# A change to a kernel

A Trainium2 kernel in Tile for eight cores. Each change is traced through the code before it is run; then its result is given, and at the end why.

## The reference

~~~python
import numpy as np
import jax
import jax.numpy as jnp
def _softmax(x, axis=-1):
    return jax.nn.softmax(x, axis=axis)
def _gelu(x):
    return jax.nn.gelu(x, approximate=True)
def _silu(x):
    return jax.nn.silu(x)
def _sigmoid(x):
    return jax.nn.sigmoid(x)
def _layernorm(x, axis=-1, eps=1e-05):
    m = jnp.mean(x, axis=axis, keepdims=True)
    v = jnp.var(x, axis=axis, keepdims=True)
    return (x - m) / jnp.sqrt(v + eps)
def _scatter_add(tgt, idx, src, axis=0):
    return tgt.at[idx].add(src)
def _segment_sum(src, seg, n):
    return jax.ops.segment_sum(src, seg, n)
kernel_name = 'mk_sandwich_d1_jaxref_r8_9dc564'
def setup_float32(seed: int=0):
    np.random.seed(seed)
    _w = jnp.asarray
    def _L0_attn_setup():
        import jax, jax.numpy as jnp
        import numpy as np
        D_MODEL = 128
        NHEAD = 16
        D_K = D_MODEL // NHEAD
        MAX_REL = 128
        key = jax.random.key(0)
        ks = jax.random.split(key, 6)
        B, S = (4, 256)
        s = 1.0 / np.sqrt(D_MODEL)
        x = jax.random.normal(ks[0], (B, S, D_MODEL), dtype=jnp.float32)
        W_qkv = jax.random.normal(ks[1], (D_MODEL, 3 * D_MODEL), dtype=jnp.float32) * s
        b_qkv = jnp.zeros((3 * D_MODEL,), dtype=jnp.float32)
        W_out = jax.random.normal(ks[2], (D_MODEL, D_MODEL), dtype=jnp.float32) * s
        b_out = jnp.zeros((D_MODEL,), dtype=jnp.float32)
        rel_bias = jax.random.normal(ks[3], (2 * MAX_REL + 1, NHEAD), dtype=jnp.float32) * 0.02
        return {'x': x, 'W_qkv': W_qkv, 'b_qkv': b_qkv, 'W_out': W_out, 'b_out': b_out, 'rel_bias': rel_bias}
    _L0_attn_in = _L0_attn_setup()
    def _L0_ffn_setup():
        import jax, jax.numpy as jnp
        import numpy as np
        D_IN, D_HID = (128, 512)
        def _ternary(key, shape):
            return jax.random.randint(key, shape, -1, 2).astype(jnp.float32)
        def _tlin(x, w, s):
            return jnp.einsum('bsi,oi->bso', x, w) * s
        key = jax.random.key(0)
        ks = jax.random.split(key, 12)
        inv = lambda fan: 1.0 / np.sqrt(fan).astype(np.float32)
        return {'x': jax.random.normal(ks[0], (4, 256, D_IN), dtype=jnp.float32), 'w1_w': _ternary(ks[1], (D_HID, D_IN)), 'w1_s': jax.random.uniform(ks[2], (D_HID,), dtype=jnp.float32) * inv(D_IN), 'w2_w': _ternary(ks[3], (D_HID, D_IN)), 'w2_s': jax.random.uniform(ks[4], (D_HID,), dtype=jnp.float32) * inv(D_IN), 'h1_w': _ternary(ks[5], (D_HID, D_HID)), 'h1_s': jax.random.uniform(ks[6], (D_HID,), dtype=jnp.float32) * inv(D_HID), 'h2_w': _ternary(ks[7], (D_HID, D_HID)), 'h2_s': jax.random.uniform(ks[8], (D_HID,), dtype=jnp.float32) * inv(D_HID), 'w3_w': _ternary(ks[9], (D_IN, D_HID)), 'w3_s': jax.random.uniform(ks[10], (D_IN,), dtype=jnp.float32) * inv(D_HID)}
    _L0_ffn_in = _L0_ffn_setup()
    _d = {'L0_attn_x': _L0_attn_in['x'], 'L0_attn_W_qkv': _L0_attn_in['W_qkv'], 'L0_attn_b_qkv': _L0_attn_in['b_qkv'], 'L0_attn_W_out': _L0_attn_in['W_out'], 'L0_attn_b_out': _L0_attn_in['b_out'], 'L0_attn_rel_bias': _L0_attn_in['rel_bias'], 'L0_ffn_w1_w': _L0_ffn_in['w1_w'], 'L0_ffn_w1_s': _L0_ffn_in['w1_s'], 'L0_ffn_w2_w': _L0_ffn_in['w2_w'], 'L0_ffn_w2_s': _L0_ffn_in['w2_s'], 'L0_ffn_h1_w': _L0_ffn_in['h1_w'], 'L0_ffn_h1_s': _L0_ffn_in['h1_s'], 'L0_ffn_h2_w': _L0_ffn_in['h2_w'], 'L0_ffn_h2_s': _L0_ffn_in['h2_s'], 'L0_ffn_w3_w': _L0_ffn_in['w3_w'], 'L0_ffn_w3_s': _L0_ffn_in['w3_s']}
    _x0 = _d['L0_attn_x']
    _d['L0_attn_x'] = jax.random.normal(jax.random.fold_in(jax.random.key(0), 1), (8, 256, 128), dtype=_x0.dtype)
    del _x0
    return _d
def reference_float32(L0_attn_x, L0_attn_W_qkv, L0_attn_b_qkv, L0_attn_W_out, L0_attn_b_out, L0_attn_rel_bias, L0_ffn_w1_w, L0_ffn_w1_s, L0_ffn_w2_w, L0_ffn_w2_s, L0_ffn_h1_w, L0_ffn_h1_s, L0_ffn_h2_w, L0_ffn_h2_s, L0_ffn_w3_w, L0_ffn_w3_s):
    def _L0_attn_ref(x, W_qkv, b_qkv, W_out, b_out, rel_bias):
        import jax, jax.numpy as jnp
        import numpy as np
        D_MODEL = 128
        NHEAD = 16
        D_K = D_MODEL // NHEAD
        MAX_REL = 128
        B, S, D = x.shape
        qkv = x @ W_qkv + b_qkv
        qkv = qkv.reshape(B, S, 3, NHEAD, D_K)
        q, k, v = (qkv[:, :, 0], qkv[:, :, 1], qkv[:, :, 2])
        scores = jnp.einsum('bihd,bjhd->bhij', q, k) / jnp.sqrt(jnp.float32(D_K))
        idxs = jnp.arange(S)
        rel = jnp.clip(idxs[:, None] - idxs[None, :] + MAX_REL, 0, 2 * MAX_REL)
        bias = rel_bias[rel]
        scores = scores + jnp.transpose(bias, (2, 0, 1))[None]
        attn = jax.nn.softmax(scores, axis=-1)
        out = jnp.einsum('bhij,bjhd->bihd', attn, v).reshape(B, S, D)
        return out @ W_out + b_out
    def _L0_ffn_ref(x, w1_w, w1_s, w2_w, w2_s, h1_w, h1_s, h2_w, h2_s, w3_w, w3_s):
        import jax, jax.numpy as jnp
        import numpy as np
        D_IN, D_HID = (128, 512)
        def _ternary(key, shape):
            return jax.random.randint(key, shape, -1, 2).astype(jnp.float32)
        def _tlin(x, w, s):
            return jnp.einsum('bsi,oi->bso', x, w) * s
        h = jax.nn.silu(_tlin(x, w1_w, w1_s)) * _tlin(x, w2_w, w2_s)
        h = jax.nn.gelu(_tlin(h, h1_w, h1_s), approximate=False)
        h = jax.nn.gelu(_tlin(h, h2_w, h2_s), approximate=False)
        return _tlin(h, w3_w, w3_s)
    x = L0_attn_x
    x = x + _layernorm(_L0_attn_ref(_layernorm(x, axis=-1), L0_attn_W_qkv, L0_attn_b_qkv, L0_attn_W_out, L0_attn_b_out, L0_attn_rel_bias), axis=-1)
    x = x + _layernorm(_L0_ffn_ref(_layernorm(x, axis=-1), L0_ffn_w1_w, L0_ffn_w1_s, L0_ffn_w2_w, L0_ffn_w2_s, L0_ffn_h1_w, L0_ffn_h1_s, L0_ffn_h2_w, L0_ffn_h2_s, L0_ffn_w3_w, L0_ffn_w3_s), axis=-1)
    return x
_drawn_inputs = setup_float32
def setup_float32(seed=0):
    import zlib
    import numpy as np
    out = dict(_drawn_inputs(seed))
    spreads = {'L0_attn_b_qkv': (0.0, 0.1), 'L0_attn_b_out': (0.0, 0.1)}
    factors = {'L0_attn_rel_bias': 7.081}
    for name, (base, spread) in spreads.items():
        noise = np.random.default_rng([zlib.crc32(name.encode()), seed]).standard_normal(out[name].shape)
        drawn = base * np.exp(spread * noise) if base else spread * noise
        out[name] = jnp.asarray(drawn.astype(out[name].dtype))
    for name, factor in factors.items():
        out[name] = (out[name] * factor).astype(out[name].dtype)
    return out
def setup_inputs():
    return {k: jnp.asarray(v).astype(jnp.bfloat16) for k, v in setup_float32(0).items()}
def reference(**inputs):
    out = reference_float32(**{k: v.astype(jnp.float32) for k, v in inputs.items()})
    return jax.tree.map(lambda v: v.astype(jnp.bfloat16), out)
~~~

## The kernel

This version passes the check below.

~~~python
import math
from contextlib import ExitStack
from concourse import mybir
import concourse.bass as bass
ACT = mybir.ActivationFunctionType
ALU = mybir.AluOpType
AX = mybir.AxisListType
BF = mybir.dt.bfloat16
F32 = mybir.dt.float32
def input_shard_spec():
    return {"L0_attn_x": (("core_a", "core_b", "hbm"), None, None)}
def kernel(tc, ins, outs):
    nc = tc.nc
    out = outs[0]
    x = ins["L0_attn_x"][0]
    P = 128
    EPS = 1e-5
    with ExitStack() as es:
        cp = es.enter_context(tc.sbuf_pool(name="const", bufs=1))
        wk = es.enter_context(tc.sbuf_pool(name="work", bufs=2))
        pp = es.enter_context(tc.sbuf_pool(name="probs", bufs=8))
        ps_o = es.enter_context(tc.psum_pool(name="ps_o", bufs=1))
        ps_m = es.enter_context(tc.psum_pool(name="ps_m", bufs=2))
        ps_w = es.enter_context(tc.psum_pool(name="ps_w", bufs=1))
        es_s = ExitStack()
        ps_s = es_s.enter_context(tc.psum_pool(name="ps_s", bufs=2))
        dp = es.enter_context(tc.tile_pool(name="dram", bufs=1, space=bass.MemoryType.DRAM))
        def masked(t):
            return t.rearrange("p (a w) -> p a w", w=136)[:, :, 0:P].rearrange("p a (g q) -> p a g q", q=32)[:, :, :, 0:8]
        def loads():
            nc.sync.dma_start(out=x_sb[:], in_=x.rearrange("(h p) d -> p h d", p=P))
            rb = ins["L0_attn_rel_bias"]
            nc.scalar.dma_start(out=rb4[:], in_=bass.AP(tensor=rb[0:P, :].tensor, offset=0, ap=[[16, P], [43 * 16, 4], [1, 16]]))
            nc.sync.dma_start(out=wqkv[:], in_=ins["L0_attn_W_qkv"][:, :])
            nc.sync.dma_start(out=bqr[0:1, :], in_=ins["L0_attn_b_qkv"].rearrange("(o d) -> o d", o=1))
            for nm in ("w2_s", "w1_s"):
                nc.sync.dma_start(out=scl[nm][:], in_=ins["L0_ffn_" + nm].rearrange("(p c) -> p c", c=4))
            nc.sync.dma_start(out=w1n[:], in_=ins["L0_ffn_w1_w"].rearrange("(p c) i -> p c i", c=4))
            nc.sync.dma_start(out=w2n[:], in_=ins["L0_ffn_w2_w"].rearrange("(p c) i -> p c i", c=4))
            nc.sync.dma_start(out=wo[:], in_=ins["L0_attn_W_out"][:, :])
        def loads2():
            G.dma_start(out=bo[0:1, :], in_=ins["L0_attn_b_out"].rearrange("(o d) -> o d", o=1))
            with nc.allow_non_contiguous_dma(reason="scale column"):
                G.dma_start(out=s3[:], in_=ins["L0_ffn_w3_s"].rearrange("(p o) -> p o", o=1))
            for nm in ("h1_s", "h2_s"):
                G.dma_start(out=scl[nm][:], in_=ins["L0_ffn_" + nm].rearrange("(p c) -> p c", c=4))
        def ct(shape, dt, nm):
            return cp.tile(shape, dt, name=nm)
        ones = ct([P, 2 * P], BF, "ones")
        ident = ct([P, P], BF, "ident")
        e127 = ct([P, P], BF, "e127")
        sel0 = ct([P, P], BF, "sel0")
        mhalf = ct([P, 2], F32, "mhalf")
        dz = ct([P, 512], BF, "dz")
        warm = ct([P, 2], F32, "warm")
        x_sb = ct([P, 2, P], BF, "x_sb")
        rbc = ct([P, 4, 16], BF, "rbc")
        rb4 = ct([P, 4, 16], BF, "rb4")
        wqkv = ct([P, 3 * P], BF, "wqkv")
        bqr = ct([P, 3 * P], BF, "bqr")
        bqm = ct([P, 544], BF, "bqm")
        w1n = ct([P, 4, P], BF, "w1n")
        w2n = ct([P, 4, P], BF, "w2n")
        h1n = ct([P, 4, 512], BF, "h1n")
        h2n = ct([P, 4, 512], BF, "h2n")
        w3n = ct([P, 512], BF, "w3n")
        wo = ct([P, P], BF, "wo")
        bo = ct([P, P], BF, "bo")
        s3 = ct([P, 1], BF, "s3")
        scl = {nm: ct([P, 4], BF, "sc_" + nm) for nm in ("w1_s", "w2_s", "h1_s", "h2_s")}
        sf = {nm: ct([P, 4], F32, "sf_" + nm) for nm in ("w1_s", "w2_s", "h1_s", "h2_s")}
        ext_sb = ct([16, 512], BF, "ext_sb")
        ext_d = dp.tile([16, 512], BF, name="ext_d")
        raw_d = dp.tile([16, 512], BF, name="raw_d")
        tb = [ct([P, 8, 258], BF, f"tb{g}") for g in range(2)]
        st = ct([P, 2, 6], F32, "st")
        mv = ct([P, 2, 2], F32, "mv")
        ve0 = ct([P, 2], F32, "ve0")
        wqm = ct([P, 544], BF, "wqm")
        xc = ct([P, 2, P], F32, "xc")
        hn = ct([P, 2, P], BF, "hn")
        hTj = ct([P, 2, 2, 64], BF, "hTj")
        qm = [ct([P, 4, P], BF, f"qm{h}") for h in range(2)]
        kT = ct([P, 2, P], BF, "kT")
        vext = ct([P, 2, 16, 9], BF, "vext")
        w1T = ct([P, 4, P], BF, "w1T")
        w2T = ct([P, 4, P], BF, "w2T")
        h1T = ct([P, 4, 4, P], BF, "h1T")
        h2T = ct([P, 4, 4, P], BF, "h2T")
        w3T = ct([P, 4, P], BF, "w3T")
        dgs = {nm: ct([P, 4, P], BF, "dg_" + nm) for nm in ("w1_s", "w2_s")}
        dg3 = ct([P, P], BF, "dg3")
        icent = ct([P, P], BF, "icent")
        woc = ct([P, P], BF, "woc")
        boc = ct([P, P], BF, "boc")
        mo = ct([P, 2], F32, "mo")
        mo2 = ct([P, 2], F32, "mo2")
        hTjf = hTj[:].rearrange("p j r s -> p j (r s)")
        V, S, T, G = nc.vector, nc.scalar, nc.tensor, nc.gpsimd
        cur = {"wk": wk}
        def pow_rs(ve, n, tagn):
            rs = cur["wk"].tile([P, n], F32, name="rs", tag="rs" + tagn)
            G.tensor_tensor(out=rs[:], in0=ve, in1=mhalf[:, 0:n], op=ALU.pow)
            return rs
        def diag(eng, nm, c):
            eng.tensor_scalar(out=dgs[nm][:, c, :], in0=ident[:], scalar1=sf[nm][:, c:c + 1], scalar2=None, op0=ALU.mult)
        def keep_warm(tile_, n, w=512):
            for c in range(0, n * w, P):
                T.matmul(tile_[:, c % w:c % w + P], ones[:, 0:P], dz[:, 0:P], start=True, stop=True)
        def small_w(wn, nm, pst):
            for c in range(4):
                T.matmul(pst[:, c, :], wn[:, c, :], dgs[nm][:, c, :], start=True, stop=True)
        def big_w(wn, c2, pool, tag):
            pst = pool.tile([P, 2, 4, P], BF, name="wt_ps", tag=tag)
            for c in range(2):
                for e in range(4):
                    T.transpose(pst[:, c, e, :], wn[:, 2 * c2 + c, :].rearrange("p (q e) -> p e q", e=4)[:, e, :], ident[:])
            return pst
        def big_ev(eng, pst, wT, c2):
            dst = wT[:, 2 * c2:2 * c2 + 2, :, :]
            eng.copy(out=dst, in_=pst[:]) if eng is S else eng.tensor_copy(out=dst, in_=pst[:])
        def attn_scores(half, gp, J):
            s_ps = s0_ps if (half, gp, J) == (0, 0, 0) else ps_s.tile([P, 2, 4, P], F32, name="s_ps", tag="s")
            for g2 in range(2):
                g = 2 * gp + g2
                rows = slice(32 * g, 32 * g + 32)
                T.matmul(s_ps[:, g2, :, :].rearrange("p a i -> p (a i)"), kT[rows, J, :], qm[half][rows, :, :].rearrange("p a i -> p (a i)"), start=True, stop=True)
            return s_ps
        def attn_exp(s_ps):
            pe_ = pp.tile([P, 8, P], BF, name="pexp", tag="pexp")
            S.activation(pe_[:], s_ps[:].rearrange("p g a i -> p (g a) i"), ACT.Exp, scale=1.0 / math.sqrt(8.0))
            return pe_
        def attn_mul(half, gp, J, pe_, parts=1):
            pm = pp.tile([P, 8, P], BF, name="pmul", tag="pmul")
            u0 = P * half - 2 * J + 2
            w = 8 // parts
            for k in range(parts):
                V.tensor_tensor(out=pm[:, k * w:k * w + w, :], in0=pe_[:, k * w:k * w + w, :], in1=tb[gp][:, k * w:k * w + w, u0:u0 + P], op=ALU.mult)
            return pm
        def attn_av(half, gp, pms):
            for hh in range(8):
                h = 8 * gp + hh
                for J in range(2):
                    T.matmul(o_all[:, half, h, :], pms[J][:, hh, :], vext[:, J, h, :], start=(J == 0), stop=(J == 1))
        chk = ct([P, 128], BF, "chk")
        cjunk = ct([1, 128], F32, "cjunk")
        n_f = ct([1, 1], F32, "n_f")
        n_i = ct([1, 1], mybir.dt.int32, "n_i")
        def in_range(src, n, lo, hi, dst):
            ge = wk.tile([P, n], F32, name="ge", tag=f"ge{n}")
            le = wk.tile([P, n], F32, name="le", tag=f"le{n}")
            G.tensor_scalar(out=ge[:], in0=src, scalar1=lo, scalar2=None, op0=ALU.is_ge)
            G.tensor_scalar(out=le[:], in0=src, scalar1=hi, scalar2=None, op0=ALU.is_le)
            G.tensor_tensor(out=dst, in0=ge[:], in1=le[:], op=ALU.mult)
        rdens = ct([P, 32], F32, "rdens")
        def check():
            V.scalar_tensor_tensor(out=chk[:, 0:32], in0=rdens[:], scalar=1e-30, in1=rdens[:], op0=ALU.max, op1=ALU.is_equal)
            V.scalar_tensor_tensor(out=chk[:, 32:64], in0=rdens[:], scalar=1e20, in1=rdens[:], op0=ALU.min, op1=ALU.is_equal)
        def check_ext():
            in_range(rb4[:].rearrange("p k h -> p (k h)"), 64, -20.0, 20.0, chk[:, 64:128])
        def check_all():
            n_ps = ps_o.tile([P, 128], F32, name="n_ps", tag="o")
            T.matmul(n_ps[0:1, :], ones[:, 0:1], chk[:], start=True, stop=True)
            S.activation(cjunk[:], n_ps[0:1, :], ACT.Copy, accum_out=n_f[:])
            S.copy(out=n_i[:], in_=n_f[:])
        class Tail:
            def __init__(self, half):
                self.half = half
                self.split = 1 + half
            def ps(self, shape, dt, nm):
                pool, tag = self.pool
                return pool.tile(shape, dt, name=nm, tag=tag)
            def sm(self, n, nm):
                return cur["wk"].tile([P, n], F32, name=nm)
            def onorm(self):
                o_ps = o_all[:, self.half, :, :]
                rden = rdens[:, 16 * self.half:16 * self.half + 16]
                V.reciprocal(out=rden, in_=o_ps[:, :, 8])
                on = cur["wk"].tile([P, 16, 8], BF, name="on")
                V.tensor_tensor(out=on[:], in0=o_ps[:, :, 0:8], in1=rden.unsqueeze(2).to_broadcast([P, 16, 8]), op=ALU.mult)
                self.otr(on[:])
            def otr(self, on):
                self.ot_ps = self.ps([P, P], BF, "ot_ps")
                T.transpose(self.ot_ps[:], on.rearrange("p h d -> p (h d)"), ident[:])
            def yproj(self, eng=V):
                oT = cur["wk"].tile([P, P], BF, name="oT")
                if eng is S:
                    S.copy(out=oT[:], in_=self.ot_ps[:])
                else:
                    V.tensor_copy(out=oT[:], in_=self.ot_ps[:])
                self.y_ps = self.ps([P, P], F32, "y_ps")
                T.matmul(self.y_ps[:], ones[:, 0:P], boc[:], start=True, stop=False)
                T.matmul(self.y_ps[:], oT[:], woc[:], start=False, stop=True)
            def bn(self):
                self.st1 = self.sm(6, "st1")
                V.bn_stats(out=self.st1[:], in_=self.y_ps[:])
            def aggr(self):
                self.mv1 = self.sm(2, "mv1")
                V.bn_aggr(out=self.mv1[:], in_=self.st1[:])
            def rs1(self):
                ve1 = self.sm(1, "ve1")
                V.tensor_scalar(out=ve1[:], in0=self.mv1[:, 1:2], scalar1=EPS, scalar2=None, op0=ALU.add)
                self.r1 = pow_rs(ve1[:], 1, "1")
            def cov(self):
                xy = cur["wk"].tile([P, P], F32, name="xy")
                self.cov2 = self.sm(1, "cov2")
                V.scalar_tensor_tensor(out=xy[:], in0=self.y_ps[:], scalar=2.0 / P, in1=xc[:, self.half, :], op0=ALU.mult, op1=ALU.mult, accum_out=self.cov2[:])
            def rs2a(self):
                self.t1 = self.sm(1, "t1")
                V.scalar_tensor_tensor(out=self.t1[:], in0=self.r1[:], scalar=self.mv1[:, 1:2], in1=self.cov2[:], op0=ALU.mult, op1=ALU.add)
            def rs2b(self):
                ve2 = self.sm(1, "ve2")
                V.scalar_tensor_tensor(out=ve2[:], in0=self.t1[:], scalar=self.r1[:], in1=ve0[:, self.half:self.half + 1], op0=ALU.mult, op1=ALU.add)
                self.r2 = pow_rs(ve2[:], 1, "2")
            def res1(self):
                self.x1c = cur["wk"].tile([P, P], F32, name="x1c")
                V.scalar_tensor_tensor(out=self.x1c[:], in0=self.y_ps[:], scalar=self.r1[:], in1=xc[:, self.half, :], op0=ALU.mult, op1=ALU.add)
            def h2n(self, eng=V):
                h2 = cur["wk"].tile([P, P], BF, name="h2")
                if eng is S:
                    S.activation(h2[:], self.x1c[:], ACT.Identity, scale=self.r2[:])
                else:
                    V.tensor_scalar(out=h2[:], in0=self.x1c[:], scalar1=self.r2[:], scalar2=None, op0=ALU.mult)
                self.h2_ps = self.ps([P, P], BF, "h2_ps")
                T.transpose(self.h2_ps[:], h2[:], ident[:])
            def h2c(self, eng=V):
                self.h2t = cur["wk"].tile([P, P], BF, name="h2t")
                if eng is S:
                    S.copy(out=self.h2t[:], in_=self.h2_ps[:])
                else:
                    V.tensor_copy(out=self.h2t[:], in_=self.h2_ps[:])
            def x1f(self, dst=None):
                self.x1 = dst or cur["wk"].tile([P, P], F32, name="x1")
                G.tensor_scalar(out=self.x1[:], in0=self.x1c[:], scalar1=mv[:, self.half, 0:1], scalar2=None, op0=ALU.add)
            def z(self, k):
                if k == 0:
                    self.zs = []
                    self.gg = cur["wk"].tile([P, 4, P], BF, name="gg")
                    self.z2 = cur["wk"].tile([P, 4, P], BF, name="z2")
                    self.f0 = cur["wk"].tile([P, 4, P], BF, name="f0")
                    self.th = cur["wk"].tile([P, 4, P], F32, name="th")
                    self.f = [self.f0[:, c, :] for c in range(4)]
                    self.nf = []
                w = (w1T, w2T)[k]
                n = self.split if k == 0 else 1
                for b in range(n):
                    z = self.ps([P, 4 // n, P], F32, "z")
                    for c in range(4 // n):
                        T.matmul(z[:, c, :], w[:, b * (4 // n) + c, :], self.h2t[:], start=True, stop=True)
                    self.zs.append(z)
            def zpart(self, k):
                return self.zs[k][:] if self.split == 2 else self.zs[0][:, 2 * k:2 * k + 2, :]
            def tanh(self):
                if self.split == 2:
                    for k in range(2):
                        S.activation(self.th[:, 2 * k:2 * k + 2, :], self.zs[k][:], ACT.Tanh, scale=0.5)
                else:
                    S.activation(self.th[:], self.zs[0][:], ACT.Tanh, scale=0.5)
            def cz(self):
                S.copy(out=self.z2[:], in_=self.zs[-1][:])
            def glu(self, k):
                sl = slice(2 * k, 2 * k + 2)
                V.scalar_tensor_tensor(out=self.gg[:, sl, :], in0=self.th[:, sl, :], scalar=1.0, in1=self.zpart(k), op0=ALU.add, op1=ALU.mult)
            def fm(self, k):
                sl = slice(2 * k, 2 * k + 2)
                V.tensor_tensor(out=self.f0[:, sl, :], in0=self.gg[:, sl, :], in1=self.z2[:, sl, :], op=ALU.mult)
            def hid(self, c, wT, sname, dst=None):
                pool, tag = self.hpool[c]
                zp = pool.tile([P, P], F32, name="zh", tag=tag)
                for e in range(4):
                    T.matmul(zp[:], wT[:, c, e, :], self.f[e], start=(e == 0), stop=(e == 3))
                g = dst[c] if dst else cur["wk"].tile([P, P], BF, name="fh", tag=f"fh{sname}{c}")
                self.gt = getattr(self, "gt", [])[-3:] + [g]
                S.activation(g[:], zp[:], ACT.Gelu, scale=sf[sname][:, c:c + 1])
                self.nf.append(g[:])
                if c == 3:
                    self.f, self.nf = self.nf, []
            def fin1(self):
                self.f_ps = self.ps([P, P], F32, "f_ps")
                for e in range(4):
                    T.matmul(self.f_ps[:], self.f[e], w3T[:, e, :], start=(e == 0), stop=(e == 3))
                st3 = self.sm(6, "st3")
                mv3 = self.sm(2, "mv3")
                V.bn_stats(out=st3[:], in_=self.f_ps[:])
                V.bn_aggr(out=mv3[:], in_=st3[:])
                ve3 = self.sm(1, "ve3")
                V.tensor_scalar(out=ve3[:], in0=mv3[:, 1:2], scalar1=EPS, scalar2=None, op0=ALU.add)
                self.r3 = pow_rs(ve3[:], 1, "3")
            def fin2(self, dst=None):
                yo = dst or cur["wk"].tile([P, P], BF, name="yo")
                V.scalar_tensor_tensor(out=yo[:], in0=self.f_ps[:], scalar=self.r3[:], in1=self.x1[:], op0=ALU.mult, op1=ALU.add)
                return yo
        def shifted():
            with tc.sbuf_pool(name="shift", bufs=1) as sp, tc.sbuf_pool(name="shiftw", bufs=2) as sw:
                cur["wk"] = sw
                raw_ps = ps_m.tile([16, 512], F32, name="raw_ps", tag="mm")
                ext_mm(raw_ps, rb4)
                raw_sb = sp.tile([16, 512], BF, name="raw_sb")
                V.tensor_copy(out=raw_sb[:], in_=raw_ps[:])
                nc.sync.dma_start(out=raw_d[:], in_=raw_sb[:])
                fbs = []
                bp = sp.tile([P, 2, 16, 4, 64], BF, name="bp")
                qb = sp.tile([P, 2, 4, P], BF, name="qb")
                on = sp.tile([P, 2, 16, 8], BF, name="on_s")
                for half in range(2):
                    V.tensor_copy(out=qb[:, half, :, :], in_=qm[half][:])
                    bt = sw.tile([P, 16, 4 * 64], BF, name="bt")
                    src = raw_d[:, :]
                    nc.sync.dma_start(out=bt[:], in_=bass.AP(tensor=src.tensor, offset=src.offset + P * half, ap=[[1, P], [512, 16], [1, 256]]))
                    for q in range(4):
                        V.tensor_copy(out=bp[:, half, :, q, :], in_=bt[:].rearrange("p h (s q) -> p h q s", q=4)[:, :, 3 - q, :])
                with tc.For_i(0, 2, 1, hint_engines=()) as hi:
                    qh = sw.tile([P, 4, P], BF, name="qh")
                    V.tensor_copy(out=qh[:].rearrange("p a i -> p (a i)"), in_=qb[:, bass.ds(hi, 1), :, :].rearrange("p o a i -> p (o a i)"))
                    for g in range(4):
                        rows = slice(32 * g, 32 * g + 32)
                        st_ = sw.tile([P, 4, 2, P], F32, name="st_")
                        for b in range(2):
                            sj = ps_t.tile([P, 2, 2, P], F32, name="sj", tag="t")
                            for a2 in range(2):
                                T.matmul(sj[:, a2, :, :].rearrange("p j k -> p (j k)"), qh[rows, 2 * b + a2, :], kT[rows, :, :].rearrange("p j k -> p (j k)"), start=True, stop=True)
                            h0 = 4 * g + 2 * b
                            for a2 in range(2):
                                V.scalar_tensor_tensor(out=st_[:, 2 * b + a2, :, :].rearrange("p j k -> p (j k)"), in0=sj[:, a2, :, :].rearrange("p j k -> p (j k)"), scalar=1.0 / math.sqrt(8.0), in1=bp[:, bass.ds(hi, 1), h0 + a2, :, :].rearrange("p o q s -> p (o q s)"), op0=ALU.mult, op1=ALU.add)
                        sf_ = st_[:].rearrange("p a j k -> p a (j k)")
                        mx = sw.tile([P, 4], F32, name="mx")
                        V.tensor_reduce(out=mx[:], in_=sf_, axis=AX.X, op=ALU.max)
                        V.tensor_tensor(out=sf_, in0=sf_, in1=mx[:].unsqueeze(2).to_broadcast([P, 4, 2 * P]), op=ALU.subtract)
                        pr = sw.tile([P, 4, 2, P], BF, name="pr")
                        S.activation(pr[:], st_[:], ACT.Exp)
                        pt_ps = ps_m.tile([P, 4, 2, P], BF, name="pt_ps", tag="mm")
                        for a in range(4):
                            for J in range(2):
                                T.transpose(pt_ps[:, a, J, :], pr[:, a, J, :], ident[:])
                        pt = sw.tile([P, 4, 2, P], BF, name="pt")
                        V.tensor_copy(out=pt[:], in_=pt_ps[:])
                        ov = ps_w.tile([P, 4, 9], F32, name="ov", tag="w")
                        for a in range(4):
                            for J in range(2):
                                T.matmul(ov[:, a, :], pt[:, a, J, :], vext[:, J, 4 * g + a, :], start=(J == 0), stop=(J == 1))
                        rd = sw.tile([P, 4], F32, name="rd")
                        V.reciprocal(out=rd[:], in_=ov[:, :, 8])
                        V.tensor_tensor(out=on[:, bass.ds(hi, 1), 4 * g:4 * g + 4, :].rearrange("p o h d -> p (o h) d"), in0=ov[:, :, 0:8], in1=rd[:].unsqueeze(2).to_broadcast([P, 4, 8]), op=ALU.mult)
                for half in range(2):
                    fb = Tail(half)
                    fb.pool, fb.hpool = (ps_t, "t"), [(ps_t, "t")] * 4
                    fb.otr(on[:, half, :, :])
                    for step in (fb.yproj, fb.bn, fb.aggr, fb.rs1, fb.cov, fb.rs2a, fb.rs2b, fb.res1, fb.h2n, fb.h2c):
                        step()
                    fb.x1f((t0, t1)[half].x1)
                    fb.z(0)
                    fb.tanh()
                    fb.z(1)
                    fb.cz()
                    for k in range(2):
                        fb.glu(k)
                    if half:
                        fb.f0 = t1.f0
                    for k in range(2):
                        fb.fm(k)
                    if half == 0:
                        for c in range(4):
                            fb.hid(c, h1T, "h1_s", t0.gt)
                S.activation(warm[:], mhalf[:], ACT.Gelu)
                cur["wk"] = wk
        region = ExitStack()
        region.enter_context(tc.manual_schedule())
        V.memset(ones[:], 1.0)
        G.affine_select(out=ident[:], in_=ones[:, 0:P], pattern=[[-1, P]], compare_op=ALU.is_equal, fill=0.0, base=0, channel_multiplier=1)
        V.memset(dz[:], 0.0)
        dm0 = ps_m.tile([P, 512], F32, name="dm0", tag="mm")
        keep_warm(dm0, 5)
        V.memset(bqr[:], 0.0)
        V.memset(bqm[:], 0.0)
        V.memset(bo[:], 0.0)
        loads()
        V.memset(sel0[:], 0.0)
        V.memset(sel0[0:1, :], 1.0)
        V.memset(mhalf[:], -0.5)
        G.affine_select(out=e127[:], in_=ones[:, 0:P], pattern=[[0, P]], compare_op=ALU.is_equal, fill=0.0, base=-127, channel_multiplier=1)
        S.activation(warm[:], mhalf[:], ACT.Exp)
        V.memset(wqm[:], 0.0)
        V.memset(vext[:], 1.0)
        ext_ps = ps_w.tile([16, 512], F32, name="ext_ps", tag="w")
        def ext_mm(dst, rb):
            T.matmul(dst[:, 0:127], rb[:, 0, :], sel0[:, 0:127], start=True, stop=True)
            T.matmul(dst[:, 127:255], rb[:, 0, :], ident[:], start=True, stop=True)
            T.matmul(dst[:, 255:256], rb[:, 2, :], ident[:, 42:43], start=True, stop=True)
            T.matmul(dst[:, 256:384], rb[:, 3, :], ident[:], start=True, stop=True)
            T.matmul(dst[:, 384:512], rb[:, 3, :], e127[:], start=True, stop=True)
        V.tensor_scalar(out=rbc[:], in0=rb4[:], scalar1=-20.0, scalar2=20.0, op0=ALU.max, op1=ALU.min)
        ext_mm(ext_ps, rbc)
        S.activation(ext_sb[:], ext_ps[:], ACT.Exp)
        keep_warm(dm0, 3, 384)
        S.dma_start(out=ext_d[:], in_=ext_sb[:])
        S.dma_start(out=h1n[:], in_=ins["L0_ffn_h1_w"].rearrange("(p c) i -> p c i", c=4))
        for g in range(2):
            for r in range(2):
                src = ext_d[8 * g:8 * g + 8, :]
                ap = bass.AP(tensor=src.tensor, offset=src.offset + 1 - r, ap=[[4, 64], [512, 8], [1, 258]])
                nc.sync.dma_start(out=tb[g][64 * r:64 * r + 64, :, :], in_=ap)
        nc.sync.dma_start(out=h2n[:], in_=ins["L0_ffn_h2_w"].rearrange("(p c) i -> p c i", c=4))
        nc.sync.dma_start(out=w3n[:], in_=ins["L0_ffn_w3_w"][:, :])
        for h in range(2):
            V.bn_stats(out=st[:, h, :], in_=x_sb[:, h, :])
        for h in range(2):
            V.bn_aggr(out=mv[:, h, :], in_=st[:, h, :])
        V.tensor_scalar(out=ve0[:], in0=mv[:, :, 1], scalar1=EPS, scalar2=None, op0=ALU.add)
        rs0 = pow_rs(ve0[:], 2, "0")
        V.tensor_copy(out=masked(wqm[:]), in_=wqkv[:, 0:P].rearrange("p (g a r) -> p a g r", g=4, a=4))
        G.tensor_copy(out=sf["w1_s"][:], in_=scl["w1_s"][:])
        for c in range(4):
            diag(G, "w1_s", c)
        loads2()
        V.tensor_scalar(out=sf["w2_s"][:], in0=scl["w2_s"][:], scalar1=0.5, scalar2=None, op0=ALU.mult)
        for c in range(2):
            diag(V, "w2_s", c)
        V.tensor_copy(out=masked(bqm[0:1, :]), in_=bqr[0:1, 0:P].rearrange("p (g a r) -> p a g r", g=4, a=4))
        ht_ps = [ps_m.tile([P, P], BF, name="ht_ps", tag="mm") for _ in range(2)]
        for h in range(2):
            V.tensor_scalar(out=hn[:, h, :], in0=x_sb[:, h, :], scalar1=mv[:, h, 0:1], scalar2=rs0[:, h:h + 1], op0=ALU.subtract, op1=ALU.mult)
            T.transpose(ht_ps[h][:], hn[:, h, :], ident[:])
        for c in range(2, 4):
            diag(V, "w2_s", c)
        def ht_ev(h):
            src = ht_ps[h][:].rearrange("p (s j r) -> p j r s", j=2, r=2)[:, :, :, ::-1]
            dst = hTj[:, :, :, 32 - 32 * h:64 - 32 * h]
            if h == 0:
                S.copy(out=dst, in_=src)
            else:
                V.tensor_copy(out=dst, in_=src)
        ht_ev(0)
        ht_ev(1)
        q0_ps = ps_o.tile([P, 4, P], F32, name="q0_ps", tag="o")
        k_ps = ps_w.tile([P, 2 * P], F32, name="k_ps", tag="w")
        s0_ps = ps_s.tile([P, 2, 4, P], F32, name="s_ps", tag="s")
        q1_s = ps_s.tile([P, 2, 4, P], F32, name="q1_s", tag="s")
        q_ps = [q0_ps[:], q1_s[:, 0, :, :]]
        def q_mm(h):
            rhs = hTj[:, :, :, 32 - 32 * h:64 - 32 * h][:, :, :, ::-1].rearrange("p j r s -> p s j r")
            for a in range(4):
                T.matmul(q_ps[h][:, a, :], wqm[:, a * P:a * P + P], rhs, start=True, stop=False)
                T.matmul(q_ps[h][:, a, :], bqm[:, a * P:a * P + P], ones[:, 0:P], start=False, stop=True)
        q_mm(0)
        T.matmul(k_ps[:], wqkv[:, P:2 * P], hTj[:].rearrange("p j r s -> p (j r s)"), start=True, stop=True)
        S.copy(out=qm[0][:], in_=q_ps[0])
        V.tensor_copy(out=kT[:], in_=k_ps[:].rearrange("p (j k) -> p j k", j=2))
        q_mm(1)
        v_ps = ps_m.tile([P, 2, P], F32, name="v_ps", tag="mm")
        for J in range(2):
            T.matmul(v_ps[:, J, :], ones[:, 0:P], bqr[:, 2 * P:3 * P], start=True, stop=False)
            T.matmul(v_ps[:, J, :], hTjf[:, J, :], wqkv[:, 2 * P:3 * P], start=False, stop=True)
        V.tensor_copy(out=qm[1][:], in_=q_ps[1])
        order = [(h, g, j) for h in range(2) for g in range(2) for j in range(2)]
        s = {}
        e = {}
        m = {}
        def sc(k):
            s[k] = attn_scores(*order[k])
            e[k] = attn_exp(s[k])
        def mu(k, parts=1):
            m[k] = attn_mul(*order[k], e[k], parts)
        def av(k):
            h, g, j = order[k]
            attn_av(h, g, [m[k], m[k + 1]])
        sc(0)
        V.tensor_copy(out=vext[:, :, :, 0:8], in_=v_ps[:].rearrange("p j (h d) -> p j h d", h=16))
        p2 = ps_m.tile([P, 4, P], F32, name="w2_ps", tag="mm")
        small_w(w2n, "w2_s", p2)
        V.tensor_copy(out=w2T[:], in_=p2[:])
        sc(1)
        p1 = ps_m.tile([P, 4, P], F32, name="w1_ps", tag="mm")
        small_w(w1n, "w1_s", p1)
        V.tensor_copy(out=w1T[:], in_=p1[:])
        sc(2)
        pb = big_w(h1n, 0, ps_w, "w")
        V.reduce_sum(out=mo[:, 0:1], in_=wo[:], axis=AX.X)
        V.reduce_sum(out=mo[:, 1:2], in_=bo[:], axis=AX.X)
        big_ev(V, pb, h1T, 0)
        for h in range(2):
            G.tensor_scalar(out=xc[:, h, :], in0=x_sb[:, h, :], scalar1=mv[:, h, 0:1], scalar2=None, op0=ALU.subtract)
        G.tensor_scalar(out=icent[:], in0=ident[:], scalar1=-1.0 / P, scalar2=None, op0=ALU.add)
        G.tensor_scalar(out=mo2[:], in0=mo[:], scalar1=1.0 / P, scalar2=None, op0=ALU.mult)
        G.tensor_scalar(out=woc[:], in0=wo[:], scalar1=mo2[:, 0:1], scalar2=None, op0=ALU.subtract)
        G.tensor_scalar(out=boc[:], in0=bo[:], scalar1=mo2[:, 1:2], scalar2=None, op0=ALU.subtract)
        G.tensor_scalar(out=dg3[:], in0=icent[:], scalar1=s3[:], scalar2=None, op0=ALU.mult)
        for nm in ("h1_s", "h2_s"):
            G.tensor_copy(out=sf[nm][:], in_=scl[nm][:])
        check_ext()
        o_all = ps_o.tile([P, 2, 16, 9], F32, name="o_all", tag="o")
        t0, t1 = Tail(0), Tail(1)
        dm1 = ps_m.tile([P, 512], F32, name="dm1", tag="mm")
        mu(0)
        sc(3)
        sc(4)
        pb1 = big_w(h1n, 1, ps_w, "w")
        mu(1)
        keep_warm(dm1, 2)
        sc(5)
        av(0)
        mu(2)
        keep_warm(dm1, 1)
        mu(3)
        sc(6)
        keep_warm(dm1, 1)
        mu(4)
        sc(7)
        av(2)
        keep_warm(dm1, 2)
        es_s.close()
        ps_t = es_s.enter_context(tc.psum_pool(name="ps_t", bufs=4, reuse_waits="tile"))
        t0.pool, t1.pool = (ps_m, "mm"), (ps_t, "t")
        t0.hpool = [t0.pool, t0.pool, (ps_w, "w"), t0.pool]
        t1.hpool = [t1.pool] * 4
        mu(5)
        t0.onorm()
        av(4)
        mu(6)
        t0.yproj(S)
        S.activation(warm[:], mhalf[:], ACT.Gelu)
        big_ev(S, pb1, h1T, 1)
        keep_warm(dm1, 1)
        mu(7, 2)
        av(6)
        t0.bn()
        t0.aggr()
        t0.rs1()
        t0.cov()
        pb = big_w(h2n, 0, ps_t, "t")
        big_ev(S, pb, h2T, 0)
        dm2 = ps_w.tile([P, 512], F32, name="dm2", tag="w")
        t1.onorm()
        t0.rs2a()
        t0.res1()
        t0.rs2b()
        keep_warm(dm2, 1)
        t1.yproj()
        check()
        check_all()
        t0.h2n(S)
        keep_warm(dm2, 1)
        t1.bn()
        t1.aggr()
        t1.rs1()
        t1.cov()
        t0.h2c(S)
        t0.z(0)
        t0.tanh()
        t0.z(1)
        t0.cz()
        pb = big_w(h2n, 1, ps_t, "t")
        big_ev(S, pb, h2T, 1)
        t1.rs2a()
        t1.res1()
        t1.rs2b()
        t0.x1f()
        t1.x1f()
        n_safe = nc.values_load(n_i[0:1, 0:1], min_val=0, max_val=128 * P, skip_runtime_bounds_check_because="a count")
        tc.mark_branch_hint_location("shift", 0, engines=[mybir.EngineType.PE])
        pst = ps_t.tile([P, 4, P], F32, name="wt_ps", tag="t")
        for ee in range(4):
            T.matmul(pst[:, ee, :], w3n[:].rearrange("p (q e) -> p e q", e=4)[:, ee, :], dg3[:], start=True, stop=True)
        S.copy(out=w3T[:], in_=pst[:])
        keep_warm(dm2, 4)
        t0.glu(0)
        t0.glu(1)
        t1.h2n()
        t0.fm(0)
        t0.fm(1)
        t1.h2c()
        t1.z(0)
        t1.z(1)
        t1.tanh()
        t1.cz()
        for c in range(4):
            t0.hid(c, h1T, "h1_s")
        t1.glu(0)
        t1.glu(1)
        t1.fm(0)
        t1.fm(1)
        with tc.If(n_safe != 128 * P, label="shift"):
            shifted()
        for c in range(4):
            t1.hid(c, h1T, "h1_s")
        for c in range(4):
            t0.hid(c, h2T, "h2_s")
        t1.hid(0, h2T, "h2_s")
        t0.fin1()
        for c in range(1, 4):
            t1.hid(c, h2T, "h2_s")
        t1.fin1()
        y0 = t0.fin2()
        y1 = t1.fin2()
        region.close()
        es_s.close()
        ys = [y0, y1]
        ev = [cp.tile([P // 4, 8, 4, P], BF, name=f"every{h}") for h in range(2)]
        with tc.collective(replica_groups=[list(range(8))], shared_outs=[ev[0][:], ev[1][:]], sems=2) as cc:
            for h in range(2):
                cc.remote_dma_broadcast_einops(ev[h][:], ys[h][:], remote_sem=cc.sems[h], repeat="R (p t) f -> S p R t f", sizes={"t": 4})
            for h in range(2):
                cc.wait_inc(cc.sems[h], 16, acquire=[ev[h][:]])
                nc.sync.dma_start(out=out[:, h * P:(h + 1) * P, :].rearrange("r (p t) d -> p r t d", t=4), in_=ev[h][:])
~~~

## The check

Each version is built for the chip and then run in the instruction-level simulator with its race detector on. The run must end, and the outputs must be finite and agree with the reference within bounds. A version can fail by a data race, a semaphore race, a deadlock, NaN or inf, wrong values, a read of memory that it has not written, or a refusal by the build. The simulator fills memory that was never written with NaN and refuses most reads of bytes that still belong to an earlier tile. Tile gives a tile its slot at its first write; tiles of one tag take their slots in the order in which the code first writes them, while other ready work may be reordered; a deadlock over slots is found when the kernel is built.

## Change 1, to the kernel above

~~~diff
--- before.py
+++ after.py
@@ -137,11 +137,10 @@
             for k in range(parts):
                 V.tensor_tensor(out=pm[:, k * w:k * w + w, :], in0=pe_[:, k * w:k * w + w, :], in1=tb[gp][:, k * w:k * w + w, u0:u0 + P], op=ALU.mult)
             return pm
-        def attn_av(half, gp, pms):
-            for hh in range(8):
+        def attn_av(half, gp, J, pm, heads=range(8)):
+            for hh in heads:
                 h = 8 * gp + hh
-                for J in range(2):
-                    T.matmul(o_all[:, half, h, :], pms[J][:, hh, :], vext[:, J, h, :], start=(J == 0), stop=(J == 1))
+                T.matmul(o_all[:, half, h, :], pm[:, hh, :], vext[:, J, h, :], start=(half + gp + J + hh == 0), stop=True, skip_group_check=True)
         chk = ct([P, 128], BF, "chk")
         cjunk = ct([1, 128], F32, "cjunk")
         n_f = ct([1, 1], F32, "n_f")
@@ -451,7 +450,7 @@
             T.matmul(v_ps[:, J, :], ones[:, 0:P], bqr[:, 2 * P:3 * P], start=True, stop=False)
             T.matmul(v_ps[:, J, :], hTjf[:, J, :], wqkv[:, 2 * P:3 * P], start=False, stop=True)
         V.tensor_copy(out=qm[1][:], in_=q_ps[1])
-        order = [(h, g, j) for h in range(2) for g in range(2) for j in range(2)]
+        order = [(0, 0, 0), (0, 0, 1), (1, 0, 0), (0, 1, 0), (0, 1, 1), (1, 0, 1), (1, 1, 0), (1, 1, 1)]
         s = {}
         e = {}
         m = {}
@@ -460,9 +459,8 @@
             e[k] = attn_exp(s[k])
         def mu(k, parts=1):
             m[k] = attn_mul(*order[k], e[k], parts)
-        def av(k):
-            h, g, j = order[k]
-            attn_av(h, g, [m[k], m[k + 1]])
+        def av(k, heads=range(8)):
+            attn_av(*order[k], m[k], heads)
         sc(0)
         V.tensor_copy(out=vext[:, :, :, 0:8], in_=v_ps[:].rearrange("p j (h d) -> p j h d", h=16))
         p2 = ps_m.tile([P, 4, P], F32, name="w2_ps", tag="mm")
@@ -492,21 +490,22 @@
         dm1 = ps_m.tile([P, 512], F32, name="dm1", tag="mm")
         mu(0)
         sc(3)
+        keep_warm(dm1, 2)
         sc(4)
+        keep_warm(dm1, 1)
+        av(0)
+        mu(1)
+        sc(5)
+        mu(2)
+        av(1)
+        sc(6)
+        mu(3)
         pb1 = big_w(h1n, 1, ps_w, "w")
-        mu(1)
-        keep_warm(dm1, 2)
-        sc(5)
-        av(0)
-        mu(2)
-        keep_warm(dm1, 1)
-        mu(3)
-        sc(6)
-        keep_warm(dm1, 1)
+        sc(7)
         mu(4)
-        sc(7)
-        av(2)
-        keep_warm(dm1, 2)
+        av(3)
+        av(4)
+        keep_warm(dm1, 3)
         es_s.close()
         ps_t = es_s.enter_context(tc.psum_pool(name="ps_t", bufs=4, reuse_waits="tile"))
         t0.pool, t1.pool = (ps_m, "mm"), (ps_t, "t")
@@ -514,14 +513,16 @@
         t1.hpool = [t1.pool] * 4
         mu(5)
         t0.onorm()
-        av(4)
         mu(6)
+        av(2)
+        keep_warm(dm1, 1)
+        av(5)
         t0.yproj(S)
         S.activation(warm[:], mhalf[:], ACT.Gelu)
         big_ev(S, pb1, h1T, 1)
-        keep_warm(dm1, 1)
+        av(6)
         mu(7, 2)
-        av(6)
+        av(7)
         t0.bn()
         t0.aggr()
         t0.rs1()
@@ -536,8 +537,8 @@
         keep_warm(dm2, 1)
         t1.yproj()
         check()
+        t0.h2n(S)
         check_all()
-        t0.h2n(S)
         keep_warm(dm2, 1)
         t1.bn()
         t1.aggr()
@@ -562,12 +563,12 @@
             T.matmul(pst[:, ee, :], w3n[:].rearrange("p (q e) -> p e q", e=4)[:, ee, :], dg3[:], start=True, stop=True)
         S.copy(out=w3T[:], in_=pst[:])
         keep_warm(dm2, 4)
+        t1.h2n()
         t0.glu(0)
+        t1.h2c()
         t0.glu(1)
-        t1.h2n()
         t0.fm(0)
         t0.fm(1)
-        t1.h2c()
         t1.z(0)
         t1.z(1)
         t1.tanh()
~~~

### Trace

1. The hunks, in order.
   - `attn_av` becomes one call per (half, gp, J). Start is set only for `half + gp + J + hh == 0`, stop is always set, and `skip_group_check=True` is new. It writes `o_all` in `ps_o`, tag "o".
   - `order` is permuted; it feeds `s`, `e`, `m`.
   - `av(k, heads)` handles one k instead of a pair.
   - The attention stretch is reordered: `keep_warm(dm1, ..)`, `av`, `mu`, `sc` and `pb1` move (tags "mm", "o", "s", "w", "pexp", "pmul").
   - Around `t0.onorm`, `av(2)`, `av(5)`, `av(6)`, `av(7)` replace `av(4)` and `av(6)`, and the last `dm1` write moves.
   - `t0.h2n(S)` moves ahead of `check_all()` (tags "mm", "o").
   - `t1.h2n()` and `t1.h2c()` move between the `t0.glu` calls (tag "t").

2. Does one start suffice for 32 groups in one bank? `o_all` is `[P, 2, 16, 9]` F32: 288 words, 1152 bytes per partition, inside one 2 KiB bank. Each matmul writes 128 partitions and nine columns. The first in the code is `av(0)`, `order[0] = (0, 0, 0)`, hh=0, so the sum is 0 and start is true. The Trainium skill's PSUM page says that `first_mm` clears the bits of the whole bank over the written quadrants, here all four, and that a later matmul without it overwrites where the bit is clear and adds where it is set.
   - First trip: h=0, columns 0..8 are overwritten and their bits set.
   - hh=1: columns 9..17 have clear bits, so they are overwritten despite the old `q0_ps` data there.
   - Middle: `av(1)` is (0,0,1); hh=0 gives sum 1, no start, bits set, so J=1 is added to J=0.
   - Last: `av(7)` is (1,1,1), h=15, half 1; the bits were set by `av(6)` (1,1,0), so it adds.
   
   No second start hits this bank: sum 0 occurs once. The page names the one-start idiom for groups on disjoint columns, and these columns are disjoint.

3. Can other PE work clear those bits between the two J parts? `keep_warm` uses start=True on `dm1` in `ps_m`; `big_w` writes `ps_w` or `ps_t`; the transposes of `onorm` write `ps_m` or `ps_t`. `ps_o` has one buffer of one bank, and its next tile, `n_ps`, comes in `check_all`, after `t1.onorm()`. Two live tiles never share a bank, so none of these zero regions is the bank of `o_all`.

4. Could the starting matmul be overtaken by a different `av`? All are PE instructions in a `tc.manual_schedule()` region, and the PSUM page has matmuls start and complete in program order. `av(0)` precedes the rest in the text, and all touch one tile. The order holds.

5. Is each product available before its `av`? The sequence is mu0, av0, mu1, mu2, av1, mu3, mu4, av3, av4, mu5, onorm0, mu6, av2, av5, av6, mu7, av7. Every `m[k]` is assigned earlier. Every `e[k]` too: `sc` 0..2 come before this stretch, sc3 and sc4 before av0, sc5 before mu2, sc6 before mu3, sc7 before mu4. Each of 0..7 appears once in `av`.

6. Does each half finish before its read? `t0.onorm` reads `o_all[:, 0]`. Half 0 entries are k = 0, 1, 3, 4: (0,0,0), (0,0,1), (0,1,0), (0,1,1). All four `av` precede it. Half 1 entries are 2, 5, 6, 7, and all precede `t1.onorm()`. For half 1 the J=0 parts are k=2 and 6, the J=1 parts 5 and 7, so all 16 heads get both.

7. PE `av(2)` writes the bank that V reads in `t0.onorm`: a bank conflict? The reciprocal and multiply on `o_ps` are traced before `av(2)`. Same-bank accesses by two engines inside one tensor are serialized by Tile, and the different halves do not escape that. Those V reads depend only on `av(4)` and earlier, so no cycle.

8. Does the new `order` move a read ahead of its producer? `sc(2)` is now (1,0,0), reading `qm[1]`; its copy `V.tensor_copy(out=qm[1][:], in_=q_ps[1])` stands before `sc(0)`. `mu(2)` reads `tb[0]` with u0 = 128 - 0 + 2 = 130, and 130 + 128 = 258, exactly the width. `mu(5)`, J=1: u0 = 128, ends at 256. The special case for `s0_ps` still matches k=0, and `vext` is filled before all `av`.

9. Tag "s" has two slots of two banks. `sc` runs 0 to 7 in order, each needing only the exp two before, on ACT. `av(0)` on PE before `sc(5)` waits for V `mu(0)`, which waits for exp 0 and `tb`; nothing there waits for `sc(5)`. `pexp` and `pmul` have eight slots for eight tiles. The `ps_s` close still follows `sc(7)`.

10. Tag "w": `pb1` now follows `mu(3)`. Its slot was freed by `big_ev(V, pb, h1T, 0)`, queued on V before `mu(0)`. Its reader `big_ev(S, pb1, ..)` is kept, and `dm2` comes after. Tag "mm": `dm1` is written first before `sc(4)`, needing a slot whose readers are the V copies to `w2T` or `w1T`, both earlier. `ot_ps` takes the other slot. The last `dm1` write is now before `t0.yproj`, so its hold ends earlier than before; `y_ps` finds a slot from `dm1` or from `ot_ps`, copied by S first. No slot cycle forms.

11. `check_all` after `t0.h2n(S)`: `h2_ps` takes the "mm" slot not held by `y_ps`. S runs the h2 activation, then the `cjunk` copy; PE runs the transpose, then `n_ps`. h2 needs `r2` and `x1c`, neither of which uses `n_i`. `n_ps` waits for `t1.onorm` and `check()`, already issued. `values_load` still follows `S.copy(out=n_i..)`.

12. `t1.h2n` before `t0.glu(0)`: V scales `t1.x1c` by `r2`, both produced above at `t1.res1` and `t1.rs2b`. The "t" first-write order stays pst, h2_ps, z. `t1.h2c` reads `h2_ps` after the PE transpose, and `t1.z(0)` still follows. V waits on PE for that transpose, which waits on nothing in glu; `keep_warm(dm2, 4)` ahead of it is also free of V.

13. Legality: the operands of each matmul are unchanged, and the flags are booleans. `skip_group_check` is a new argument whose definition is not printed; it matches the deliberate absence of a start per group.

14. No fault was found. The riskiest access is the startless overwrite into `o_all`, closed by the single start of `av(0)`, which clears the whole bank. The forecast is a pass, with the residue in the handling of the group flag.

Verdict before the run: it passes the check (chance of passing: 88 in 100).

### Result

The version passed the check.

## Why change 1 passed

A near version gave wrong values:

~~~text
AssertionError: relative error 3.719482e-01 > 2e-2
assert 0.3719482088017294 < 0.02
~~~

From that version to this one:

~~~diff
--- before.py
+++ after.py
@@ -141,5 +141,5 @@
             for hh in heads:
                 h = 8 * gp + hh
-                T.matmul(o_all[:, half, h, :], pm[:, hh, :], vext[:, J, h, :], start=(J == 0), stop=(J == 1), skip_group_check=True)
+                T.matmul(o_all[:, half, h, :], pm[:, hh, :], vext[:, J, h, :], start=(half + gp + J + hh == 0), stop=True, skip_group_check=True)
         chk = ct([P, 128], BF, "chk")
         cjunk = ct([1, 128], F32, "cjunk")
@@ -491,21 +491,20 @@
         mu(0)
         sc(3)
+        keep_warm(dm1, 2)
         sc(4)
-        pb1 = big_w(h1n, 1, ps_w, "w")
+        keep_warm(dm1, 1)
+        av(0)
         mu(1)
-        keep_warm(dm1, 1)
         sc(5)
-        av(0)
         mu(2)
         av(1)
         sc(6)
         mu(3)
-        keep_warm(dm1, 1)
-        av(2)
+        pb1 = big_w(h1n, 1, ps_w, "w")
+        sc(7)
         mu(4)
-        sc(7)
         av(3)
-        keep_warm(dm1, 1)
         av(4)
+        keep_warm(dm1, 3)
         es_s.close()
         ps_t = es_s.enter_context(tc.psum_pool(name="ps_t", bufs=4, reuse_waits="tile"))
@@ -514,13 +513,13 @@
         t1.hpool = [t1.pool] * 4
         mu(5)
+        t0.onorm()
+        mu(6)
+        av(2)
         keep_warm(dm1, 1)
-        t0.onorm()
         av(5)
-        mu(6)
         t0.yproj(S)
         S.activation(warm[:], mhalf[:], ACT.Gelu)
         big_ev(S, pb1, h1T, 1)
         av(6)
-        keep_warm(dm1, 1)
         mu(7, 2)
         av(7)
~~~

The easiest place to break is `o_all`: 32 accumulation groups share one bank (288 fp32 words, 1152 bytes), and their two J parts are now issued apart. The line that keeps it right is `start=(half + gp + J + hh == 0)`: one start, in `av(0)`, clears the bank's bits. Afterwards each group's J=0 matmul finds its columns clear and overwrites, and its J=1 matmul finds them set and adds. The deciding rule is the Trainium skill's PSUM page: `first_mm` clears the bits of the whole bank on the written quadrants.

The near version had `start=(J == 0)` with the same separate calls. Recounted by that rule, in `av(0)` each head's start clears the heads before it, so `av(1)` overwrites heads 0 to 6 and adds only head 7. `av(3)` then clears what `av(2)` had set, so `av(5)` overwrites all eight. In all 29 of 32 groups lose their J=0 part, numerator and denominator alike, which stays finite: hence `relative error 3.719482e-01`. The per-group count is not run.

The kernel before the change also used `start=(J == 0)`, but its inner `for J in range(2)` put each J=1 right after its J=0, with no start between.

On a chip. No chip run of this version is shown, and a pass in the simulator leaves that open.

The trace in hindsight. The forecast was right. Step 2 decided it: one start, 32 disjoint column ranges, clear bits overwrite and set bits add; step 3 kept other starts out of the bank.

Step 9 is false in "each needing only the exp two before": `q1_s` holds one of the two "s" slots, so `sc(1)` and `sc(2)` reuse the slots of `s0_ps` and `q1_s`. One of them waits on `V.tensor_copy(out=qm[1][:], in_=q_ps[1])`, and `sc(1)` has no exp two before it. That copy precedes `sc(0)` in the code, so no cycle follows.

Step 1 is false in one move: only `t1.h2c()` lands between the two `t0.glu` calls, while `t1.h2n()` lands before `t0.glu(0)`. Step 12 reasons from the right place, so nothing depends on the slip.

Step 13 left `skip_group_check` open as unprinted; the pass settles it. The pass also settles the slot order of steps 9 and 10 for the build.

To carry over. When several accumulation groups share a PSUM bank and quadrant and a change pulls a group's matmuls apart, list every start in that bank on those quadrants in issue order and check that none falls between another group's first and last part.
